# A change to a kernel

A Trainium2 kernel in Tile. Each change is traced through the code before it is run; then its result is given, and at the end why.

## The inputs

From the reference program:

~~~python
kernel_name = 'mk_seq_preln_d1_jaxref_r4_48d2ce'
~~~

The reference program's inputs, by name, type and shape:

~~~text
L0_attn_x: float32 [4, 2048, 256]
L0_attn_ln_w: float32 [256]
L0_attn_ln_b: float32 [256]
L0_attn_W_in: float32 [256, 1024]
L0_attn_conv_w: float32 [512, 1, 4]
L0_attn_conv_b: float32 [512]
L0_attn_W_xproj: float32 [512, 144]
L0_attn_W_dt: float32 [16, 512]
L0_attn_b_dt: float32 [512]
L0_attn_A_log: float32 [512, 64]
L0_attn_D: float32 [512]
L0_attn_W_out: float32 [512, 256]
L0_ffn_w_gate: int32 [768, 256]
L0_ffn_w_up: int32 [768, 256]
L0_ffn_w_down: int32 [256, 768]
~~~

## The kernel

This version passes the check below.

~~~python
import numpy as np
from contextlib import ExitStack
import concourse.bass as bass
import concourse.tile as tile
import concourse.bacc as _bacc
from concourse import mybir
from concourse.bass_utils import run_bass_kernel_spmd
from concourse.masks import make_identity
from concourse._compat import with_exitstack
F32 = mybir.dt.float32
BF16 = mybir.dt.bfloat16
I32 = mybir.dt.int32
AF = mybir.ActivationFunctionType
ALU = mybir.AluOpType
PSUM = bass.MemoryType.PSUM
DRAM = bass.MemoryType.DRAM
P = 128
T = 512
DM = 256
DI = 512
NS = 64
HID = 768
EPS = 1e-5
NSLOT = 6
EXP_LN = "natural_log_exp_and_others"
DVE_PAIRS = 3
LA = 3
C_AT = [0, 0] + [round(64 * k / 15) for k in range(1, 16)] + [64] * 16
EVAC_AT = [10, 18]
EXT_AT = 20
LOAD_AT = [15, 2, 5, 8]
RATE = 450
CLUSTER_AT = (9, 10, 11)
def layout_constants():
    sel = np.zeros((96, 16, 128), np.float32)
    for s in range(3):
        for d in range(2):
            for p in range(16):
                sel[s * 32 + d * 16 + p, p, d * 64 : (d + 1) * 64] = 1.0
    ext = np.zeros((128, 8, 32), np.float32)
    perm = np.zeros((128, 128), np.float32)
    for cg in range(4):
        for i in range(2):
            for t in range(8):
                for d in range(2):
                    c = (t % 2) * 16 + d * 8 + cg * 2 + i
                    ext[cg * 32 + i * 16 + 2 * t + d, t, c] = 1.0
                    perm[(t // 2) * 32 + c, d * 64 + (cg * 2 + i) * 8 + t] = 1.0
    return sel, ext, perm
@with_exitstack
def mamba_ffn_kernel(
    ctx: ExitStack,
    tc: tile.TileContext,
    x, ln_w, ln_b, W_in, conv_w, conv_b, W_xproj, W_dt, b_dt, A_log, Dp, W_out,
    w_gate, w_up, w_down, sel, ext, perm, out,
):
    nc = tc.nc
    B, L, _ = x.shape
    NQ = L // T
    ctx.enter_context(tc.manual_schedule())
    cp = ctx.enter_context(tc.tile_pool(name="cp", bufs=1))
    wk = ctx.enter_context(tc.tile_pool(name="wk", bufs=1))
    pd = ctx.enter_context(tc.tile_pool(name="pd", bufs=2, space=PSUM))
    pe = ctx.enter_context(tc.tile_pool(name="pe", bufs=4, space=PSUM))
    pc = ctx.enter_context(tc.tile_pool(name="pc", bufs=2, space=PSUM))
    dr = ctx.enter_context(tc.tile_pool(name="dr", bufs=2, space=DRAM))
    held = [0]
    def done():
        held[0] -= 1
    def dense_ps(name):
        held[0] += 1
        return pd.tile([P, T], F32, tag="dense", name=name)
    def w8(name):
        return wk.tile([P, 4, T], F32, tag="w8", name=name, bufs=2)
    def w4(name):
        return wk.tile([P, 2, T], F32, tag="w4", name=name, bufs=3)
    def w2(name):
        return wk.tile([P, T], F32, tag="w2", name=name, bufs=4)
    def w1(name):
        return wk.tile([P, T], BF16, tag="w1", name=name, bufs=3)
    def small(name, n):
        return wk.tile([P, n], F32, tag="sm%d" % n, name=name, bufs=4)
    nc.scalar.preload_act_table_set(EXP_LN)
    ident = cp.tile([P, P], F32, tag="ident", name="ident")
    make_identity(nc, ident)
    eps = cp.tile([P, 1], F32, tag="eps", name="eps")
    nc.vector.memset(eps, EPS)
    ring = cp.tile([P, NSLOT, 8, T], F32, tag="ring", name="ring")
    win = cp.tile([P, 2, 2 * DI], F32, tag="win", name="win")
    nc.sync.dma_start(win, W_in.rearrange("(k p) n -> p k n", p=P))
    wx = cp.tile([P, 4, 16], F32, tag="wx", name="wx")
    wxp = cp.tile([P, 4, 32], F32, tag="wxp", name="wxp")
    wbc = cp.tile([P, 4, 128], F32, tag="wbc", name="wbc")
    wxv = W_xproj.rearrange("(k p) n -> p k n", p=P)
    nc.sync.dma_start(wx, wxv[:, :, 0:16])
    nc.sync.dma_start(wbc, wxv[:, :, 16:144])
    nc.vector.memset(wxp, 0.0)
    nc.vector.tensor_copy(wxp[:, :, 0:16], wx)
    wdt = cp.tile([P, DI], F32, tag="wdt", name="wdt")
    nc.vector.memset(wdt, 0.0)
    for k in range(4):
        nc.sync.dma_start(wdt[32 * k : 32 * k + 16, :], W_dt)
    wout = cp.tile([P, 4, DM], F32, tag="wout", name="wout")
    nc.sync.dma_start(wout, W_out.rearrange("(k p) n -> p k n", p=P))
    cw = cp.tile([P, 4, 4], F32, tag="cw", name="cw")
    nc.sync.dma_start(cw, conv_w.rearrange("(k p) o t -> p k (o t)", p=P))
    cb = cp.tile([P, 4], F32, tag="cb", name="cb")
    nc.sync.dma_start(cb, conv_b.rearrange("(k p) -> p k", p=P))
    bdt = cp.tile([P, 4], F32, tag="bdt", name="bdt")
    nc.sync.dma_start(bdt, b_dt.rearrange("(k p) -> p k", p=P))
    dd = cp.tile([P, 4], F32, tag="dd", name="dd")
    nc.sync.dma_start(dd, Dp.rearrange("(k p) -> p k", p=P))
    lnw = cp.tile([P, 2], F32, tag="lnw", name="lnw")
    nc.sync.dma_start(lnw, ln_w.rearrange("(k p) -> p k", p=P))
    lnb = cp.tile([P, 2], F32, tag="lnb", name="lnb")
    nc.sync.dma_start(lnb, ln_b.rearrange("(k p) -> p k", p=P))
    selb = cp.tile([96, 16, P], BF16, tag="selb", name="selb")
    sv = sel.rearrange("k p m -> k (p m)")
    for h in range(4):
        st = w2("selst%d" % h)
        nc.sync.dma_start(st[0:96, :], sv[:, h * T : (h + 1) * T])
        nc.vector.tensor_copy(
            selb.rearrange("k p m -> k (p m)")[:, h * T : (h + 1) * T], st[0:96, :]
        )
    exs = cp.tile([P, 8, 32], F32, tag="exs", name="exs")
    nc.sync.dma_start(exs, ext)
    prm = cp.tile([P, P], F32, tag="prm", name="prm")
    nc.sync.dma_start(prm, perm)
    a2 = cp.tile([P, 2, P], F32, tag="a2", name="a2")
    al = w2("al")[:, 0:256]
    alv = al.rearrange("p (d j n) -> p j d n", d=2, j=2)
    nc.sync.dma_start(
        al.rearrange("p (k n) -> p k n", k=4), A_log.rearrange("(k p) n -> p k n", p=P)
    )
    al2 = w2("al2")[:, 0:256]
    al2v = al2.rearrange("p (j d n) -> p j d n", d=2, j=2)
    nc.vector.tensor_copy(al2v, alv)
    pa = dense_ps("pa")
    for j in range(2):
        nc.tensor.transpose(pa[:, j * P : (j + 1) * P], al2[:, j * P : (j + 1) * P], ident)
    a2f = a2.rearrange("p j n -> p (j n)")
    nc.scalar.activation(a2f, pa[:, 0:256], AF.Exp)
    nc.vector.tensor_scalar(a2f, a2f, -1.0, None, ALU.mult)
    wgu = cp.tile([P, 2, 2 * HID], F32, tag="wgu", name="wgu")
    wd = cp.tile([P, 6, DM], F32, tag="wd", name="wd")
    for m, src in enumerate((w_gate, w_up)):
        for k in range(6):
            ti = wk.tile([P, DM], I32, tag="w2", name="wi%d_%d" % (m, k), bufs=4)
            nc.sync.dma_start(ti, src[k * P : (k + 1) * P, :])
            tf = w2("wf%d_%d" % (m, k))[:, 0:DM]
            nc.vector.tensor_scalar(tf, ti, 1.0 / 127.0, None, ALU.mult)
            pw = dense_ps("pw%d_%d" % (m, k))
            for c in range(2):
                nc.tensor.transpose(
                    pw[:, c * P : (c + 1) * P], tf[:, c * P : (c + 1) * P], ident
                )
            nc.scalar.copy(
                wgu[:, :, m * HID + k * P : m * HID + (k + 1) * P],
                pw[:, 0:256].rearrange("p (c m) -> p c m", c=2),
            )
    for c in range(2):
        for k3 in range(3):
            ti = wk.tile([P, DM], I32, tag="w2", name="wdi%d_%d" % (c, k3), bufs=4)
            nc.sync.dma_start(
                ti, w_down[c * P : (c + 1) * P, k3 * DM : (k3 + 1) * DM]
            )
            tf = w2("wdf%d_%d" % (c, k3))[:, 0:DM]
            nc.vector.tensor_scalar(tf, ti, 1.0 / 127.0, None, ALU.mult)
            pw = dense_ps("pwd%d_%d" % (c, k3))
            for j in range(2):
                nc.tensor.transpose(
                    pw[:, j * P : (j + 1) * P], tf[:, j * P : (j + 1) * P], ident
                )
            nc.scalar.copy(
                wd[:, k3 * 2 : k3 * 2 + 2, c * P : (c + 1) * P],
                pw[:, 0:256].rearrange("p (j m) -> p j m", j=2),
            )
    cz = cp.tile([P, 64, 32], F32, tag="cz", name="cz")
    nc.vector.memset(cz.rearrange("p a b -> p (a b)"), 0.0)
    carry = cp.tile([P, 256], F32, tag="carry", name="carry")
    ctail = cp.tile([P, 4, 3], F32, tag="ctail", name="ctail")
    def layer_stats(src, name):
        mv = wk.tile([P, 4, 2], F32, tag="mv", name="mv" + name, bufs=2)
        for s in range(4):
            st = wk.tile([P, 6], F32, tag="bst", name="st%s%d" % (name, s), bufs=4)
            nc.vector.bn_stats(st, src[:, s, :])
            nc.vector.bn_aggr(mv[:, s, :], st)
            if s == 1:
                yield
        return mv
    def layer_scale(mv, name):
        ve = small("ve" + name, 4)
        nc.vector.tensor_scalar(ve, mv[:, :, 1], EPS, None, ALU.add)
        rs = small("rs" + name, 4)
        nc.scalar.activation(rs, ve, AF.Ln)
        nc.scalar.activation(rs, rs, AF.Exp, scale=-0.5)
        yield
        t = small("nt" + name, 4)
        nc.vector.tensor_tensor(t, rs, rs, ALU.mult)
        nc.vector.scalar_tensor_tensor(t, t, -0.5, ve, ALU.mult, ALU.mult)
        nc.vector.scalar_tensor_tensor(rs, t, 1.5, rs, ALU.add, ALU.mult)
        nm = small("nm" + name, 4)
        nc.vector.scalar_tensor_tensor(nm, mv[:, :, 0], -1.0, rs, ALU.mult, ALU.mult)
        return rs, nm
    def as_tok(t):
        return t.rearrange("p a t -> p (a t)").rearrange("p (s c) -> p s c", s=4)
    def normalise(dst, src, sc):
        rs, nm = sc
        for s in range(4):
            nc.scalar.activation(
                dst[:, s, :], src[:, s, :], AF.Identity, bias=nm[:, s : s + 1], scale=rs[:, s : s + 1]
            )
            if s == 1:
                yield
        yield
    def stream(jobs):
        pend = None
        for mms, ev in jobs:
            ps = None
            for f, cost in mms:
                if pend:
                    pend[0](pend[1])
                    done()
                    pend = None
                ps = f(ps)
                yield cost
            pend = (ev, ps)
        pend[0](pend[1])
        done()
        yield
    def transposes(src, c, name):
        def f(ps):
            ps = dense_ps("pt%s_%d" % (name, c))
            for s in range(4):
                nc.tensor.transpose(ps[:, s * P : (s + 1) * P], src[:, s, c * P : (c + 1) * P], ident)
            return ps
        return [(f, 440)]
    def project(w, o, xT, name):
        def piece(c):
            def f(ps):
                if c == 0:
                    ps = dense_ps(name)
                nc.tensor.matmul(ps, w[:, c, o : o + P], xT[:, c, :], start=(c == 0), stop=(c == 1))
                return ps
            return f
        return [(piece(0), 860), (piece(1), 860)]
    def front(F):
        nm_, b, q = F["nm"], F["b"], F["q"]
        xt = as_tok(w4("x" + nm_))
        tok = x[b, q * T : (q + 1) * T, :].rearrange("(s p) c -> p s c", p=P)
        nc.sync.dma_start(xt, tok)
        for _ in range(3):
            yield
        mv = yield from layer_stats(xt, "a" + nm_)
        sc = yield from layer_scale(mv, "a" + nm_)
        xn = as_tok(w4("xn" + nm_))
        yield from normalise(xn, xt, sc)
        mv = yield from layer_stats(xn, "b" + nm_)
        sc = yield from layer_scale(mv, "b" + nm_)
        nc.vector.tensor_tensor(xt, xt, xn, ALU.add)
        rsum = dr.tile([P, 4, DM], F32, tag="rsum", name="rsum" + nm_)
        nc.sync.dma_start(rsum, xt)
        yield
        yield from normalise(xn, xn, sc)
        xnT = w4("xnT" + nm_)
        def ev_t(c):
            def ev(ps):
                nc.scalar.activation(
                    xnT[:, c, :], ps, AF.Identity, bias=lnb[:, c : c + 1], scale=lnw[:, c : c + 1]
                )
            return ev
        yield from stream([(transposes(xn, c, "f" + nm_), ev_t(c)) for c in range(2)])
        u = w8("u" + nm_)
        xis = {}
        def conv(k):
            xi = xis.pop(k)
            for j in range(3):
                nc.vector.scalar_tensor_tensor(
                    u[:, k, :], xi[:, j : j + T], cw[:, k, j : j + 1], u[:, k, :], ALU.mult, ALU.add
                )
            nc.vector.tensor_copy(ctail[:, k, :], xi[:, T : T + 3])
        def ev_x(k):
            def ev(ps):
                if k:
                    conv(k - 1)
                xi = wk.tile([P, T + 3], F32, tag="xi", name="xi%s_%d" % (nm_, k), bufs=1)
                xis[k] = xi
                if q == 0:
                    nc.vector.memset(xi[:, 0:3], 0.0)
                else:
                    nc.vector.tensor_copy(xi[:, 0:3], ctail[:, k, :])
                nc.scalar.copy(xi[:, 3 : T + 3], ps)
                nc.scalar.activation(
                    u[:, k, :], ps, AF.Identity, bias=cb[:, k : k + 1], scale=cw[:, k, 3:4]
                )
            return ev
        szs = []
        def ev_z(k):
            def ev(ps):
                if k == 0:
                    conv(3)
                if k % 2 == 0:
                    szs.append(w4("sz%s_%d" % (nm_, k)))
                nc.scalar.copy(szs[k // 2][:, k % 2, :], ps)
            return ev
        jobs = [(project(win, k * P, xnT, "pi%s_%d" % (nm_, k)), ev_x(k)) for k in range(4)]
        jobs += [(project(win, DI + k * P, xnT, "pz%s_%d" % (nm_, k)), ev_z(k)) for k in range(4)]
        yield from stream(jobs)
        yield -1
        nc.scalar.activation(u, u, AF.Silu)
        for h in range(2):
            nc.scalar.activation(szs[h], szs[h], AF.Silu)
        nc.scalar.preload_act_table_set(EXP_LN)
        yield
        szd = dr.tile([P, 4, T], F32, tag="szd", name="szd" + nm_)
        qd = dr.tile([P, 4, T], F32, tag="qd", name="qd" + nm_)
        b2 = wk.tile([P, T], F32, tag="b2", name="b2" + nm_, bufs=2)
        c2 = wk.tile([P, T], F32, tag="c2", name="c2" + nm_, bufs=1)
        dtr = w2("dtr" + nm_)
        def mm_bc(k):
            def f(ps):
                if k == 0:
                    ps = dense_ps("pb" + nm_)
                nc.tensor.matmul(ps, wbc[:, k, :], u[:, k, :], start=(k == 0), stop=(k == 3))
                return ps
            return f
        def ev_bc(ps):
            nc.scalar.copy(b2[0:64, :], ps[0:64, :])
            nc.scalar.copy(c2[64:128, :], ps[64:128, :])
            nc.sync.dma_start(b2[64:128, :], b2[0:64, :])
            nc.sync.dma_start(c2[0:64, :], c2[64:128, :])
        def mm_dt(ps):
            ps = dense_ps("pdt" + nm_)
            for k in range(4):
                nc.tensor.matmul(
                    ps[32 * k : 32 * k + 32, :], wxp[:, k, :], u[:, k, :], start=True, stop=True
                )
            return ps
        def ev_dt(ps):
            nc.scalar.copy(dtr, ps)
        yield from stream(
            [([(mm_dt, 940)], ev_dt), ([(mm_bc(k), 860) for k in range(4)], ev_bc)]
        )
        dusc = dr.tile([DI, T], F32, tag="dusc", name="dusc" + nm_)
        dsc = dr.tile([3, DI, T], BF16, tag="dsc", name="dsc" + nm_)
        for k in range(4):
            pv = dense_ps("pv%s_%d" % (nm_, k))
            nc.tensor.matmul(pv, wdt[:, k * P : (k + 1) * P], dtr, start=True, stop=True)
            yield 860
            e = w2("e%s_%d" % (nm_, k))
            nc.scalar.activation(e, pv, AF.Abs, bias=bdt[:, k : k + 1])
            r = w2("r%s_%d" % (nm_, k))
            nc.scalar.activation(r, pv, AF.Relu, bias=bdt[:, k : k + 1])
            done()
            nc.scalar.activation(e, e, AF.Exp, scale=-1.0)
            yield
            yield
            w = w2("w%s_%d" % (nm_, k))
            nc.vector.tensor_scalar(w, e, 1.0, None, ALU.add)
            nc.vector.scalar_tensor_tensor(e, w, -1.0, e, ALU.add, ALU.subtract)
            yield
            yield
            nc.scalar.activation(w, w, AF.Ln)
            yield
            nc.vector.tensor_tensor(w, w, e, ALU.subtract)
            nc.vector.tensor_tensor(r, r, w, ALU.add)
            nc.vector.tensor_tensor(w, r, u[:, k, :], ALU.mult)
            nc.sync.dma_start(dusc[k * P : (k + 1) * P, :], w)
            yield
            yield
            hi = w1("hi%s_%d" % (nm_, k))
            nc.scalar.copy(hi, r)
            nc.vector.tensor_tensor(e, r, hi, ALU.subtract)
            yield
            yield
            mid = w1("mid%s_%d" % (nm_, k))
            nc.scalar.copy(mid, e)
            lo = w1("lo%s_%d" % (nm_, k))
            nc.vector.tensor_tensor(lo, e, mid, ALU.subtract)
            for i, part in enumerate((hi, mid, lo)):
                nc.sync.dma_start(dsc[i, k * P : (k + 1) * P, :], part)
        F.update(b2=b2, c2=c2, dusc=dusc, dsc=dsc)
        for k in range(4):
            qq = w2("qq%s_%d" % (nm_, k))
            nc.vector.scalar_tensor_tensor(
                qq, u[:, k, :], dd[:, k : k + 1], szs[k // 2][:, k % 2, :], ALU.mult, ALU.mult
            )
            nc.sync.dma_start(qd[:, k, :], qq)
            if k % 2 == 1:
                nc.sync.dma_start(szd[:, k - 1 : k + 1, :], szs[k // 2])
            yield
        F.update(rsum=rsum, szd=szd, qd=qd)
    def y_half(F, hf):
        nm_ = F["nm"]
        if hf == 0:
            F["y2"] = w8("y2" + nm_)
        y2 = F["y2"]
        for rh in range(2):
            py = dense_ps("py%s_%d_%d" % (nm_, hf, rh))
            for r in range(4):
                nc.tensor.matmul(
                    py[:, r * P : (r + 1) * P], F["yt"][:, rh * 4 + r, :], prm, start=True, stop=True
                )
            yv = y2.rearrange("p (d h) t -> p d h t", d=2)[:, :, hf, rh * 256 : (rh + 1) * 256]
            yv4 = yv.rearrange("p d (r t) -> p d r t", r=4)
            for w, d_ in enumerate((F["szd"], F["qd"])):
                t_ = wk.tile([P, T], F32, tag="yl", name="yl%s_%d_%d_%d" % (nm_, hf, rh, w), bufs=1)
                nc.sync.dma_start(
                    t_.rearrange("p (d t) -> p d t", d=2),
                    d_.rearrange("p (d h) t -> p d h t", d=2)[:, :, hf, rh * 256 : (rh + 1) * 256],
                )
                for n in range(4):
                    yield 220 if w == 0 else 0
                if w == 0:
                    nc.vector.tensor_tensor(
                        yv4,
                        py.rearrange("p (r d t) -> p d r t", r=4, d=2),
                        t_.rearrange("p (d r t) -> p d r t", d=2, r=4),
                        ALU.mult,
                    )
                    done()
                else:
                    nc.vector.tensor_tensor(yv, yv, t_.rearrange("p (d t) -> p d t", d=2), ALU.add)
    def back(F):
        nm_ = F["nm"]
        y2 = F["y2"]
        x1 = as_tok(w4("x1" + nm_))
        nc.sync.dma_start(x1, F["rsum"])
        def mm_tok(w, src, h, s2, k0, k1, kn, name):
            def f(ps):
                if s2 == 0 and k0 == 0:
                    ps = dense_ps(name)
                s = h * 2 + s2
                for k in range(k0, k1):
                    nc.tensor.matmul(
                        ps[:, s2 * DM : (s2 + 1) * DM],
                        src(k)[:, s * P : (s + 1) * P],
                        w[:, k, :],
                        start=(k == 0),
                        stop=(k == kn - 1),
                    )
                return ps
            return (f, 430 * (k1 - k0))
        def ev_add(h):
            def ev(ps):
                xv = x1[:, h * 2 : h * 2 + 2, :]
                nc.vector.tensor_tensor(xv, xv, ps.rearrange("p (s c) -> p s c", s=2), ALU.add)
            return ev
        yield from stream(
            [
                (
                    [
                        mm_tok(wout, lambda k: y2[:, k, :], h, s2, k0, k0 + 2, 4, "po%s_%d" % (nm_, h))
                        for s2 in range(2)
                        for k0 in (0, 2)
                    ],
                    ev_add(h),
                )
                for h in range(2)
            ]
        )
        mv = yield from layer_stats(x1, "c" + nm_)
        sc = yield from layer_scale(mv, "c" + nm_)
        xn = as_tok(w4("x1n" + nm_))
        yield from normalise(xn, x1, sc)
        xT = w4("x1T" + nm_)
        def ev_t(c):
            def ev(ps):
                nc.scalar.copy(xT[:, c, :], ps)
            return ev
        yield from stream([(transposes(xn, c, "b" + nm_), ev_t(c)) for c in range(2)])
        hma = w8("hma" + nm_)
        hmb = w4("hmb" + nm_)
        hms = [hma[:, k, :] for k in range(4)] + [hmb[:, k, :] for k in range(2)]
        def ev_g(k):
            def ev(ps):
                nc.scalar.copy(hms[k], ps)
            return ev
        def ev_u(k):
            def ev(ps):
                nc.vector.tensor_tensor(hms[k], hms[k], ps, ALU.mult)
            return ev
        yield from stream(
            [(project(wgu, k * P, xT, "pg%s_%d" % (nm_, k)), ev_g(k)) for k in range(6)]
        )
        yield -1
        nc.scalar.activation(hma, hma, AF.Silu)
        nc.scalar.activation(hmb, hmb, AF.Silu)
        nc.scalar.preload_act_table_set(EXP_LN)
        yield from stream(
            [(project(wgu, HID + k * P, xT, "pu%s_%d" % (nm_, k)), ev_u(k)) for k in range(6)]
        )
        yield from stream(
            [
                (
                    [
                        mm_tok(wd, lambda k: hms[k], h, s2, k0, k0 + 2, 6, "pf%s_%d" % (nm_, h))
                        for s2 in range(2)
                        for k0 in (0, 2, 4)
                    ],
                    ev_add(h),
                )
                for h in range(2)
            ]
        )
        tok = out[F["b"], F["q"] * T : (F["q"] + 1) * T, :].rearrange("(s p) c -> p s c", p=P)
        nc.sync.dma_start(tok, x1)
        yield
    def fill_cz(F):
        c2v = F["c2"].rearrange("p (k i t) -> p k i t", i=2, t=8)
        czv = cz.rearrange("p (k i) (j t d) -> p k i j t d", i=2, j=2, d=2)
        for d in range(2):
            for i in range(2):
                nc.vector.tensor_copy(
                    czv[d * 64 : (d + 1) * 64, :, i, i, :, d],
                    c2v[d * 64 : (d + 1) * 64, :, i, :],
                )
    seq = []
    for b in range(B):
        for q in range(NQ):
            seq.append({"nm": "%d_%d" % (b, q), "b": b, "q": q})
    NG = len(seq) * 16
    groups = {}
    mdone = set()
    def place(G):
        F, g = seq[G // 16], G % 16
        s0 = (2 * G) % NSLOT
        return F, g, s0
    def load_delta(G):
        F, g, s0 = place(G)
        stk = wk.tile([96, T], BF16, tag="stk", name="stk%d" % G, bufs=3)
        dv = F["dsc"].rearrange("s (d p) t -> s d p t", d=2)
        nc.sync.dma_start(stk, dv[:, :, g * 16 : (g + 1) * 16, :])
        groups[G] = stk
    def load_du(G, a):
        F, g, s0 = place(G)
        duv = F["dusc"].rearrange("(d p) t -> d p t", d=2)
        src = duv[:, g * 16 + a : g * 16 + a + 4, :].rearrange("d p t -> d (p t)")
        nc.sync.dma_start(
            ring[:, s0 + a // 8, a % 8 : a % 8 + 4, :].rearrange("p a t -> p (a t)"),
            src[:, None, :].to_broadcast([2, 64, 4 * T]),
        )
    def load_group(G):
        load_delta(G)
        for a in range(0, 16, 4):
            load_du(G, a)
    def mult_once(G, k, eng):
        if G < NG and (G, k) not in mdone:
            mdone.add((G, k))
            a0, a1 = ((0, DVE_PAIRS), (DVE_PAIRS, 4), (4, 8), (8, 12), (12, 16))[k]
            mult(G, eng, a0, a1)
    def mult(G, eng, a0, a1):
        F, g, s0 = place(G)
        a = a0
        while a < a1:
            m = min(4 - a % 4, a1 - a)
            v = ring[:, s0 + a // 8, a % 8 : a % 8 + m, :]
            eng.tensor_tensor(v, v, F["b2"][:, None, :].to_broadcast([P, m, T]), ALU.mult)
            a += m
    aps = {}
    def delta_mm(i):
        G, p = i // 16, i % 16
        if G >= NG:
            return
        pp = pe.tile([P, T], F32, tag="exp", name="pp%d" % i)
        nc.tensor.matmul(pp, selb[:, p, :], groups[G], start=True, stop=True)
        aps[i] = pp
    def exp_step(i):
        G, p = i // 16, i % 16
        if G >= NG:
            return
        idx = (G % 16) * 16 + p
        nc.scalar.activation(aps[i], aps[i], AF.Exp, scale=a2f[:, idx : idx + 1])
    def scan_step(i):
        G, p = i // 16, i % 16
        F, g, s0 = place(G)
        idx = g * 16 + p
        v = ring[:, s0 + p // 8, p % 8, :]
        init = 0.0 if F["q"] == 0 else carry[:, idx : idx + 1]
        nc.vector.tensor_tensor_scan(v, aps.pop(i), v, init, ALU.mult, ALU.add)
    def carry_out(G):
        F, g, s0 = place(G)
        nc.vector.tensor_copy(
            carry[:, g * 16 : (g + 1) * 16].rearrange("p (s a) -> p s a", s=2),
            ring[:, s0 : s0 + 2, :, T - 1],
        )
    con = {}
    def contract(G, step):
        F, g, s0 = place(G)
        hv = ring[:, s0 : s0 + 2].rearrange("p s a t -> p (s a) t")
        if step == 0 and g == 0:
            fill_cz(F)
        for n in range(C_AT[step], C_AT[step + 1]):
            r8, k = n // 8, n % 8
            hb, r = r8 // 4, r8 % 4
            if n % 32 == 0:
                con["pm%d" % hb] = pc.tile([P, 4, P], F32, tag="pm", name="pm%d_%d" % (G, hb))
            cg, i = k % 4, k // 4
            blk = r8 * 8 + cg * 2 + i
            nc.tensor.matmul(
                con["pm%d" % hb][cg * 32 : cg * 32 + 32, r, :],
                cz[:, blk, :],
                hv[:, :, blk * 8 : blk * 8 + 8],
                start=(i == 0),
                stop=(i == 1),
            )
        if step in EVAC_AT:
            hb = EVAC_AT.index(step)
            if hb == 0:
                con["mm"] = wk.tile([P, 8, 16, 8], F32, tag="mm", name="mm%d" % G, bufs=1)
            nc.scalar.copy(
                con["mm"][:, hb * 4 : hb * 4 + 4].rearrange("p r a t -> p (r a t)"),
                con["pm%d" % hb].rearrange("p r m -> p (r m)"),
            )
        if step == EXT_AT:
            con["ext"] = (G, con["mm"])
        if step >= EXT_AT and con.get("ext", (None,))[0] == G and (held[0] <= 1 or step == 31):
            mm = con.pop("ext")[1]
            ex = dense_ps("ex%d" % G)
            con["ex"] = (G, step, ex)
            for jl in range(2):
                for jh in range(4):
                    nc.tensor.matmul(
                        ex[jh * 32 : jh * 32 + 32, 0:P],
                        exs[:, jh * 2 + jl, :],
                        mm[:, :, :, jh * 2 + jl],
                        start=(jl == 0),
                        stop=(jl == 1),
                    )
        if "ex" in con and con["ex"][0] == G and (step >= con["ex"][1] + 2 or step == 31):
            ex = con.pop("ex")[2]
            if g % 8 == 0:
                F["yt"] = wk.tile([P, 8, P], F32, tag="yt", name="yt%d" % G, bufs=1)
            nc.scalar.copy(
                F["yt"][:, :, (g % 8) * 16 : (g % 8) * 16 + 16],
                ex[:, 0:P].rearrange("p (r a) -> p r a", r=8),
            )
            done()
            if g % 8 == 7:
                urgent.append(y_half(F, g // 8))
                if g == 15:
                    work.append(back(F))
                    n = G // 16 + 2
                    if n < len(seq):
                        work.append(front(seq[n]))
    work = []
    held[0] = 0
    late = [0]
    urgent = []
    stat = [[0, 0], [0, 0]]
    on_urgent = [False]
    wait = [False]
    now = [0, 0]
    credit = [0]
    def dense_step(force=False):
        if not force:
            credit[0] = min(credit[0] + RATE, 3 * RATE)
            if credit[0] < 0:
                return
        while urgent or work:
            if not urgent:
                on_urgent[0] = False
            if urgent and (on_urgent[0] or held[0] <= 1):
                on_urgent[0] = True
                src = urgent
            else:
                src = work
            try:
                if src is work and wait[0]:
                    if not force and now[1] not in CLUSTER_AT:
                        return
                    wait[0] = False
                    mult_once(now[0] + 1, 0, nc.vector)
                    mult_once(now[0] + 1, 4, nc.vector)
                cst = next(src[0]) or 0
                if cst < 0:
                    wait[0], cst = True, 0
                credit[0] -= cst
                stat[src is urgent][0] += 1
                stat[src is urgent][1] += cst
                return
            except StopIteration:
                src.pop(0)
                on_urgent[0] = False
    for _ in front(seq[0]):
        pass
    load_group(0)
    load_group(1)
    for k in range(5):
        mult_once(0, k, nc.gpsimd)
    mult_once(1, 1, nc.gpsimd)
    for i in range(LA):
        delta_mm(i)
    exp_step(0)
    exp_step(1)
    if len(seq) > 1:
        work.append(front(seq[1]))
    for G in range(NG + 2):
        for p in range(16):
            i = G * 16 + p
            if G < NG:
                delta_mm(i + LA)
                exp_step(i + 2)
                scan_step(i)
                if p == 15:
                    carry_out(G)
            if 0 < G <= NG:
                contract(G - 1, p)
            if 1 < G:
                contract(G - 2, p + 16)
            if p == LOAD_AT[0] and 1 < G + 2 < NG:
                if (G + 2) % 16 == 0:
                    while "dsc" not in seq[(G + 2) // 16]:
                        late[0] += 1
                        dense_step(True)
                load_delta(G + 2)
                load_du(G + 2, 0)
                mult_once(G + 2, 1, nc.gpsimd)
            if p in LOAD_AT[1:] and G + 1 < NG:
                k = LOAD_AT.index(p)
                if G > 0:
                    load_du(G + 1, 4 * k)
                if k < 3:
                    mult_once(G + 1, 1 + k, nc.gpsimd)
            if p == 12:
                mult_once(G + 1, 4, nc.gpsimd)
                mult_once(G + 1, 0, nc.vector)
            now[0], now[1] = G, p
            dense_step()
    while urgent or work:
        dense_step(True)
    print("late", late, stat)
def kernel(
    L0_attn_x, L0_attn_ln_w, L0_attn_ln_b, L0_attn_W_in, L0_attn_conv_w, L0_attn_conv_b,
    L0_attn_W_xproj, L0_attn_W_dt, L0_attn_b_dt, L0_attn_A_log, L0_attn_D, L0_attn_W_out,
    L0_ffn_w_gate, L0_ffn_w_up, L0_ffn_w_down,
):
    arrays = [
        L0_attn_x, L0_attn_ln_w, L0_attn_ln_b, L0_attn_W_in, L0_attn_conv_w, L0_attn_conv_b,
        L0_attn_W_xproj, L0_attn_W_dt, L0_attn_b_dt, L0_attn_A_log, L0_attn_D, L0_attn_W_out,
        L0_ffn_w_gate, L0_ffn_w_up, L0_ffn_w_down,
    ]
    arrays = [np.ascontiguousarray(a) for a in arrays] + list(layout_constants())
    nc = _bacc.Bacc("TRN2", target_bir_lowering=False, num_devices=1)
    aps = []
    ins = {}
    for i, a in enumerate(arrays):
        name = "in%d" % i
        aps.append(
            nc.dram_tensor(name, a.shape, mybir.dt.from_np(a.dtype), kind="ExternalInput").ap()
        )
        ins[name] = a
    o = nc.dram_tensor("out", L0_attn_x.shape, F32, kind="ExternalOutput").ap()
    with tile.TileContext(nc) as tc:
        mamba_ffn_kernel(tc, *aps, o)
    r = run_bass_kernel_spmd(nc, [ins], core_ids=[0])
    return r.results[0]["out"]
~~~

## The check

Each version is built for the chip and then run in the instruction-level simulator with its race detector on. The run must end, and the outputs must be finite and agree with the reference within bounds. A version can fail by a data race, a semaphore race, a deadlock, NaN or inf, wrong values, a read of memory that it has not written, or a refusal by the build. The simulator fills memory that was never written with NaN and refuses most reads of bytes that still belong to an earlier tile. Tile gives a tile its slot at its first write; tiles of one tag take their slots in the order in which the code first writes them, while other ready work may be reordered; a deadlock over slots is found when the kernel is built.

## Change 1, to the kernel above

~~~diff
--- before.py
+++ after.py
@@ -30,13 +30,14 @@
 EXT_AT = 20
 LOAD_AT = [15, 2, 5, 8]
 RATE = 450
-CLUSTER_AT = (9, 10, 11)
+CLUSTER_AT = (12, 13)
 def layout_constants():
-    sel = np.zeros((96, 16, 128), np.float32)
-    for s in range(3):
-        for d in range(2):
-            for p in range(16):
-                sel[s * 32 + d * 16 + p, p, d * 64 : (d + 1) * 64] = 1.0
+    sel = np.zeros((128, 4, 128), np.float32)
+    for j in range(4):
+        for s in range(3):
+            for d in range(2):
+                for p in range(4):
+                    sel[j * 32 + s * 8 + d * 4 + p, p, d * 64 : (d + 1) * 64] = 1.0
     ext = np.zeros((128, 8, 32), np.float32)
     perm = np.zeros((128, 128), np.float32)
     for cg in range(4):
@@ -114,14 +115,10 @@
     nc.sync.dma_start(lnw, ln_w.rearrange("(k p) -> p k", p=P))
     lnb = cp.tile([P, 2], F32, tag="lnb", name="lnb")
     nc.sync.dma_start(lnb, ln_b.rearrange("(k p) -> p k", p=P))
-    selb = cp.tile([96, 16, P], BF16, tag="selb", name="selb")
-    sv = sel.rearrange("k p m -> k (p m)")
-    for h in range(4):
-        st = w2("selst%d" % h)
-        nc.sync.dma_start(st[0:96, :], sv[:, h * T : (h + 1) * T])
-        nc.vector.tensor_copy(
-            selb.rearrange("k p m -> k (p m)")[:, h * T : (h + 1) * T], st[0:96, :]
-        )
+    selb = cp.tile([P, 4, P], BF16, tag="selb", name="selb")
+    st = w2("selst")
+    nc.sync.dma_start(st, sel.rearrange("k p m -> k (p m)"))
+    nc.vector.tensor_copy(selb.rearrange("k p m -> k (p m)"), st)
     exs = cp.tile([P, 8, 32], F32, tag="exs", name="exs")
     nc.sync.dma_start(exs, ext)
     prm = cp.tile([P, P], F32, tag="prm", name="prm")
@@ -187,13 +184,17 @@
             nc.vector.bn_aggr(mv[:, s, :], st)
             if s == 1:
                 yield
-        return mv
-    def layer_scale(mv, name):
         ve = small("ve" + name, 4)
         nc.vector.tensor_scalar(ve, mv[:, :, 1], EPS, None, ALU.add)
+        yield
+        yield
+        return mv, ve
+    def layer_scale(stats, name):
+        mv, ve = stats
         rs = small("rs" + name, 4)
         nc.scalar.activation(rs, ve, AF.Ln)
         nc.scalar.activation(rs, rs, AF.Exp, scale=-0.5)
+        yield
         yield
         t = small("nt" + name, 4)
         nc.vector.tensor_tensor(t, rs, rs, ALU.mult)
@@ -249,7 +250,7 @@
         xt = as_tok(w4("x" + nm_))
         tok = x[b, q * T : (q + 1) * T, :].rearrange("(s p) c -> p s c", p=P)
         nc.sync.dma_start(xt, tok)
-        for _ in range(3):
+        for _ in range(8):
             yield
         mv = yield from layer_stats(xt, "a" + nm_)
         sc = yield from layer_scale(mv, "a" + nm_)
@@ -279,20 +280,27 @@
                     u[:, k, :], xi[:, j : j + T], cw[:, k, j : j + 1], u[:, k, :], ALU.mult, ALU.add
                 )
             nc.vector.tensor_copy(ctail[:, k, :], xi[:, T : T + 3])
-        def ev_x(k):
-            def ev(ps):
-                if k:
-                    conv(k - 1)
-                xi = wk.tile([P, T + 3], F32, tag="xi", name="xi%s_%d" % (nm_, k), bufs=1)
+        def halo(k):
+            if k not in xis:
+                xi = wk.tile([P, T + 3], F32, tag="xi", name="xi%s_%d" % (nm_, k), bufs=2)
                 xis[k] = xi
                 if q == 0:
                     nc.vector.memset(xi[:, 0:3], 0.0)
                 else:
                     nc.vector.tensor_copy(xi[:, 0:3], ctail[:, k, :])
+            return xis[k]
+        halo(0)
+        def ev_x(k):
+            def ev(ps):
+                xi = halo(k)
+                if k < 3:
+                    halo(k + 1)
                 nc.scalar.copy(xi[:, 3 : T + 3], ps)
                 nc.scalar.activation(
                     u[:, k, :], ps, AF.Identity, bias=cb[:, k : k + 1], scale=cw[:, k, 3:4]
                 )
+                if k:
+                    conv(k - 1)
             return ev
         szs = []
         def ev_z(k):
@@ -341,9 +349,11 @@
         yield from stream(
             [([(mm_dt, 940)], ev_dt), ([(mm_bc(k), 860) for k in range(4)], ev_bc)]
         )
-        dusc = dr.tile([DI, T], F32, tag="dusc", name="dusc" + nm_)
-        dsc = dr.tile([3, DI, T], BF16, tag="dsc", name="dsc" + nm_)
-        for k in range(4):
+        F.update(b2=b2, c2=c2, dusc=[], dsc=[])
+        for n, k in enumerate((0, 2, 1, 3)):
+            if n % 2 == 0:
+                dusc = dr.tile([2, P, T], F32, tag="dusc%d" % (n // 2), name="dusc%s_%d" % (nm_, n))
+                dsc = dr.tile([3, 2, P, T], BF16, tag="dsc%d" % (n // 2), name="dsc%s_%d" % (nm_, n))
             pv = dense_ps("pv%s_%d" % (nm_, k))
             nc.tensor.matmul(pv, wdt[:, k * P : (k + 1) * P], dtr, start=True, stop=True)
             yield 860
@@ -365,21 +375,25 @@
             nc.vector.tensor_tensor(w, w, e, ALU.subtract)
             nc.vector.tensor_tensor(r, r, w, ALU.add)
             nc.vector.tensor_tensor(w, r, u[:, k, :], ALU.mult)
-            nc.sync.dma_start(dusc[k * P : (k + 1) * P, :], w)
+            nc.sync.dma_start(dusc[n % 2], w)
             yield
             yield
             hi = w1("hi%s_%d" % (nm_, k))
             nc.scalar.copy(hi, r)
+            yield
             nc.vector.tensor_tensor(e, r, hi, ALU.subtract)
             yield
             yield
             mid = w1("mid%s_%d" % (nm_, k))
             nc.scalar.copy(mid, e)
+            yield
             lo = w1("lo%s_%d" % (nm_, k))
             nc.vector.tensor_tensor(lo, e, mid, ALU.subtract)
             for i, part in enumerate((hi, mid, lo)):
-                nc.sync.dma_start(dsc[i, k * P : (k + 1) * P, :], part)
-        F.update(b2=b2, c2=c2, dusc=dusc, dsc=dsc)
+                nc.sync.dma_start(dsc[i, n % 2], part)
+            if n % 2 == 1:
+                F["dusc"].append(dusc)
+                F["dsc"].append(dsc)
         for k in range(4):
             qq = w2("qq%s_%d" % (nm_, k))
             nc.vector.scalar_tensor_tensor(
@@ -403,24 +417,24 @@
                 )
             yv = y2.rearrange("p (d h) t -> p d h t", d=2)[:, :, hf, rh * 256 : (rh + 1) * 256]
             yv4 = yv.rearrange("p d (r t) -> p d r t", r=4)
+            ld = []
             for w, d_ in enumerate((F["szd"], F["qd"])):
-                t_ = wk.tile([P, T], F32, tag="yl", name="yl%s_%d_%d_%d" % (nm_, hf, rh, w), bufs=1)
+                t_ = wk.tile([P, T], F32, tag="yl", name="yl%s_%d_%d_%d" % (nm_, hf, rh, w), bufs=2)
                 nc.sync.dma_start(
                     t_.rearrange("p (d t) -> p d t", d=2),
                     d_.rearrange("p (d h) t -> p d h t", d=2)[:, :, hf, rh * 256 : (rh + 1) * 256],
                 )
-                for n in range(4):
-                    yield 220 if w == 0 else 0
-                if w == 0:
-                    nc.vector.tensor_tensor(
-                        yv4,
-                        py.rearrange("p (r d t) -> p d r t", r=4, d=2),
-                        t_.rearrange("p (d r t) -> p d r t", d=2, r=4),
-                        ALU.mult,
-                    )
-                    done()
-                else:
-                    nc.vector.tensor_tensor(yv, yv, t_.rearrange("p (d t) -> p d t", d=2), ALU.add)
+                ld.append(t_)
+            for n in range(6):
+                yield 150
+            nc.vector.tensor_tensor(
+                yv4,
+                py.rearrange("p (r d t) -> p d r t", r=4, d=2),
+                ld[0].rearrange("p (d r t) -> p d r t", d=2, r=4),
+                ALU.mult,
+            )
+            done()
+            nc.vector.tensor_tensor(yv, yv, ld[1].rearrange("p (d t) -> p d t", d=2), ALU.add)
     def back(F):
         nm_ = F["nm"]
         y2 = F["y2"]
@@ -528,14 +542,17 @@
         return F, g, s0
     def load_delta(G):
         F, g, s0 = place(G)
-        stk = wk.tile([96, T], BF16, tag="stk", name="stk%d" % G, bufs=3)
-        dv = F["dsc"].rearrange("s (d p) t -> s d p t", d=2)
-        nc.sync.dma_start(stk, dv[:, :, g * 16 : (g + 1) * 16, :])
+        stk = wk.tile([P, T], BF16, tag="stk", name="stk%d" % G, bufs=2)
+        h, r = g // 8, (g % 8) * 16
+        for j in range(4):
+            nc.sync.dma_start(
+                stk[32 * j : 32 * j + 24, :], F["dsc"][h][:, :, r + 4 * j : r + 4 * j + 4, :]
+            )
         groups[G] = stk
     def load_du(G, a):
         F, g, s0 = place(G)
-        duv = F["dusc"].rearrange("(d p) t -> d p t", d=2)
-        src = duv[:, g * 16 + a : g * 16 + a + 4, :].rearrange("d p t -> d (p t)")
+        h, r = g // 8, (g % 8) * 16 + a
+        src = F["dusc"][h][:, r : r + 4, :].rearrange("d p t -> d (p t)")
         nc.sync.dma_start(
             ring[:, s0 + a // 8, a % 8 : a % 8 + 4, :].rearrange("p a t -> p (a t)"),
             src[:, None, :].to_broadcast([2, 64, 4 * T]),
@@ -563,7 +580,10 @@
         if G >= NG:
             return
         pp = pe.tile([P, T], F32, tag="exp", name="pp%d" % i)
-        nc.tensor.matmul(pp, selb[:, p, :], groups[G], start=True, stop=True)
+        r = 32 * (p // 4)
+        nc.tensor.matmul(
+            pp, selb[r : r + 24, p % 4, :], groups[G][r : r + 24, :], start=True, stop=True
+        )
         aps[i] = pp
     def exp_step(i):
         G, p = i // 16, i % 16
@@ -710,7 +730,7 @@
                 contract(G - 2, p + 16)
             if p == LOAD_AT[0] and 1 < G + 2 < NG:
                 if (G + 2) % 16 == 0:
-                    while "dsc" not in seq[(G + 2) // 16]:
+                    while not seq[(G + 2) // 16].get("dsc"):
                         late[0] += 1
                         dense_step(True)
                 load_delta(G + 2)
@@ -722,7 +742,7 @@
                     load_du(G + 1, 4 * k)
                 if k < 3:
                     mult_once(G + 1, 1 + k, nc.gpsimd)
-            if p == 12:
+            if p == 14:
                 mult_once(G + 1, 4, nc.gpsimd)
                 mult_once(G + 1, 0, nc.vector)
             now[0], now[1] = G, p
~~~

### Trace

1. The diff in order.
 - `CLUSTER_AT` becomes (12, 13).
 - `sel` becomes [128,4,128], and `selb` [P,4,P] bf16 is loaded by one DMA through one `w2` tile.
 - `layer_stats` now builds `ve` and returns a pair; yields are added; `front` waits 8 yields.
 - Tag `xi` goes from bufs=1 to bufs=2, with a new `halo`, and `conv(k - 1)` moves to the end of `ev_x`.
 - `dusc`/`dsc` are split into two DRAM halves with tags `dusc0/1`, `dsc0/1`, in channel order (0, 2, 1, 3).
 - Tag `yl` goes to bufs=2, with both loads issued first.
 - `stk` becomes [P,T], bufs=2, filled by four DMAs of 24 rows; `load_du` reads the halves.
 - `delta_mm` contracts 24 rows at row 32*(p//4).
 - The `late` loop tests for a non-empty list, and the p == 12 multiplies move to p == 14.

2. Selection matrix. `sel[j*32 + s*8 + d*4 + p, p, d*64:(d+1)*64] = 1`. The load writes `stk[32*j : 32*j+24]` from `F["dsc"][h][:, :, r+4*j : r+4*j+4, :]`, shape (3,2,4,512), whose flat row is s*8 + d*4 + p. For p=0: r=0, column 0. For p=7: r=32, column 3. For p=15: r=96, column 3. All agree. Rows 24..31 of each strip are unwritten in `stk`; is any of them read? The matmul slices both operands `r : r + 24`, so none is. The starts 0/32/64/96 are the tile positions the Trainium skill allows for TensorE.

3. The halves. Order n=0,1 is k=0,2: channels 0..127 and 256..383, held as d=0 and d=1 of half 0. The old view `(d p)` gave d=1 the channel 256+p, and g<8 means p<128, so half 0 matches. Half 1 is k=1,3: channels 128..255 and 384..511, matching g>=8 with r=(g%8)*16. DMA `dusc[n % 2]` is [128,512], equal to `w`. The values close.

4. Is half 1 present when first indexed? `late` guarantees only half 0 before group 0 of a sequence. Half 1 is wanted at g=8, eight groups or 128 dense steps later; two channels k cost roughly 15 yields each, with one 860 charge per channel against 450 a step. Urgent work before then is limited. No missing index is likely.

5. `stk` with bufs=2. `load_delta(G+2)` runs at p=15 of group G. The last reader of `stk` G is `delta_mm(16G+15)`, issued at p=12 since LA=3. Live tiles at p=15 are G+1 and G+2, which is two. This fits.

6. SBUF space. The previous total is near the limit. Constant tiles: ring 98304, win 8192, wgu 12288, cz 8192, wd 6144, selb 4096, wout 4096 and the rest give about 150,520 bytes; wk gives about 61,676. That is about 212,200 against about 212,800 usable (about 208 KiB). The change: selb −3072, stk −1024, xi +2060, yl +2048, net +12 bytes, or about +32 if each `xi` is rounded up to 32 bytes. With small tiles rounded likewise, the total stays a few hundred bytes below the limit. It fits narrowly.

7. `yl` with bufs=2. Two tiles are loaded per `rh`, and both multiplies and adds are written before the next `rh` takes slots. `y_half` generators in `urgent` run one after another. No third tile is live.

8. `sm4` with bufs=4: `ve`, `rs`, `nt`, `nm` per normalisation; the next `ve` follows the end of `normalise`. It closes. `w2` in the dt loop still holds `dtr`, `e`, `r`, `w`, four tiles.

9. Tag `xi` with bufs=2. Are more than two tiles live at a first write? The evacuations by hand:
 - Before the jobs: `halo(0)` makes xi0, first written by VectorE (`memset` when q == 0). One slot is taken.
 - `ev_x(0)`: `halo(0)` returns xi0; `if k < 3: halo(k + 1)` makes xi1. Two slots are taken. `if k:` is false, so no conv runs.
 - `ev_x(1)`: `halo(1)` returns xi1; then `halo(2)` creates xi2 and writes `nc.vector.memset(xi[:, 0:3], 0.0)`. Only after that, at the end of the function, stands `conv(0)`, which reads xi0 in three `scalar_tensor_tensor` and a `tensor_copy`.
 So xi2's first write needs the slot of xi0, and xi0's readers are written after it. Three tiles are wanted from two slots.

10. Could the scheduler place `conv(0)` ahead of that memset? Its inputs are xi0, filled by `nc.scalar.copy` in `ev_x(0)`, and `u[:, 0, :]`, so it does not depend on xi2. Reordering would let it through. But the kernel enters `tc.manual_schedule()`, and its bookkeeping counts slots in written order: `held[0]` gates `pd`, LA=3 keeps exactly four `exp` tiles, and the old `ev_x` ran `conv(k - 1)` before taking the single `xi`. All of this is consistent with kept program order. Both the memset and `conv(0)` are on VectorE, which the Trainium skill describes as a strict FIFO queue. In written order the memset waits for the release of xi0, which waits for `conv(0)` behind it: a cycle.

11. When is it met? In `front(seq[0])`, drained before the group loop, so at the first tile on every schedule that keeps the written order. It repeats at `ev_x(2)` with xi3 against `conv(1)`.

12. Weighing. Selection rows, halves, `stk`, `yl` and space close. The remaining finding is the slot cycle of `xi`, on `halo(k + 1)` before `conv(k - 1)` with bufs=2. The forecast is a deadlock over slots found when the kernel is built; the one way out is a reordering of `conv(0)` that the manual schedule makes unlikely.

Verdict before the run: it deadlocks (chance of passing: 10 in 100).

### Result

The version deadlocked.

~~~text
DeadlockException: Deadlock detected!
Tile xi0_0_2_368 (needed by I-369, InstMemset from kernel.py::288) is waiting for a slot of tag 'xi' of pool 'wk' (bufs=2); all of that tag's slots are held by xi0_0_0_356, xi0_0_1_361.
Tile pz0_0_0_396 (needed by I-397, InstMatmult from kernel.py::244) is waiting for a slot of tag 'dense' of pool 'pd' (bufs=2); all of that tag's slots are held by pi0_0_2_376, pi0_0_3_387.
If the tiles on a line above must be live at the same time, raise bufs= for their tag or give some of them another tag.
  line 774, in kernel: with tile.TileContext(nc) as tc:
~~~

## Trying a fix

Step 9 already found it: xi0_0_2, first written by InstMemset, wants a slot of xi (bufs=2) held by xi0_0_0 and xi0_0_1, ahead of `conv(0)`. The dense line, pz0_0_0 behind pi0_0_2 and pi0_0_3, follows from that stall. The repair writes `conv(k - 1)` before `halo(k + 1)`.

~~~diff
--- before.py
+++ after.py
@@ -294,6 +294,4 @@
             def ev(ps):
                 xi = halo(k)
-                if k < 3:
-                    halo(k + 1)
                 nc.scalar.copy(xi[:, 3 : T + 3], ps)
                 nc.scalar.activation(
@@ -302,4 +300,6 @@
                 if k:
                     conv(k - 1)
+                if k < 3:
+                    halo(k + 1)
             return ev
         szs = []
~~~

In `ev_x(1)` the last readers of xi0 now precede the first write of xi2, and xi3 likewise follows `conv(1)`, so two slots suffice. `halo` reads only its own `ctail` column, written by the previous front. No tile or byte is added. The remaining risk is a hidden fault: the narrow space of step 6, or `ex` forced at step 31 while `py` and a work tile hold both `dense` slots. A pass is more likely than not. Chance of passing: 82 in 100.

The patched version passed the check.

The run confirms that two `xi` slots suffice once `conv(k - 1)` is written before `halo(k + 1)`, and neither risk named in the forecast appeared; the patched version was not run on a chip. The patch cures the fault for the check. `halo(k + 1)` is still written ahead of `ev_x(k + 1)`; what is given up is only its place before `conv(k - 1)` on VectorE.

## Why change 1 failed

A tile takes its slot at its first write, as the statement of Tile under "The check" says, and holds it until its accessors are done. When all slots of the tag are taken, a new first write must therefore not stand ahead of the last reader that frees its slot, where that reader cannot go before the write. Before the change, with `bufs=1`, the lines were protected by calling `conv(k - 1)` before taking `xi`.

On a chip. The build stops while the instructions are being ordered, so no program exists and nothing reaches a chip.

The trace in hindsight. The forecast before the run was right, and step 9 decided it. The result also settles step 10's doubt: the scheduler did not place `conv(0)` ahead. Step 10 rested partly on a guess about `tc.manual_schedule()`, whose body is not printed.

Step 4 is false in "roughly 15 yields each": the changed loop has twelve yields per channel, counting its one `yield 860`. The single 860 charge per channel is right, and the lower count only strengthens the step's conclusion.

The patched version has the same tiles and passed, so the space fits. It also leaves the lines of steps 2 to 5, 7 and 8 as they were.

To carry over. When a change prefetches the next tile of a tag, count the tiles of that tag whose last reader is written after the new first write; if they fill `bufs`, and the reader stands behind that write on the same engine or depends on it in another way, the build deadlocks unless the scheduler moves the reader ahead, which it did not do here.
